# AdaLN transformer block with ALiBi attention and two local-attention MLP layers

A Trainium2 kernel in raw Bass, and a series of changes to it. Each change is traced through the code, then its result is given.

The kernel runs a modulated attention block over 2 × 1024 tokens, then two layers of windowed local attention followed by a gated MLP. Each engine has its own instruction stream, and `over_tiles` lays the stages of the local layers out as a software pipeline over 16 tiles, each stage at a fixed lag and with most buffers holding two slots picked by `t % 2`. In a local attention layer the tensor engine projects, transposes and multiplies into PSUM banks, the scalar engine copies out of PSUM and takes exponentials, the vector engine does sums, maxima and normalisation, and gpsimd does squares and inverse norms. Counting semaphores, allocated separately for each layer, order every hand-over: `need(eng, sem, count)` waits only when the count is positive. Buffers of the local layers are shared by name between the two layers, and the `before` dictionary passes semaphores from one part to the next.

## The inputs

The reference program's inputs, by name, type and shape:

~~~text
L0_attn_x: float32 [2, 1024, 128]
L0_attn_Wq: float32 [128, 1024]
L0_attn_Wk: float32 [128, 256]
L0_attn_Wv: float32 [128, 256]
L0_attn_Wo: float32 [1024, 128]
L0_ffn_wqkv: float32 [2, 128, 1536]
L0_ffn_q_scale: float32 [2, 64]
L0_ffn_k_scale: float32 [2, 64]
L0_ffn_wo: float32 [2, 512, 128]
L0_ffn_ln_g: float32 [2, 128]
L0_ffn_ln_b: float32 [2, 128]
L0_ffn_w1: float32 [2, 128, 682]
L0_ffn_b1: float32 [2, 682]
L0_ffn_w2: float32 [2, 341, 128]
L0_ffn_b2: float32 [2, 128]
L0_c: float32 [2, 128]
L0_wmod: float32 [128, 768]
~~~

## The kernel

This version passes the check below. Parts that the changes do not touch are left out, as marked.

~~~python
import math
from contextlib import ExitStack
import concourse.bass as bass
import numpy as np
from concourse import mybir
F32 = mybir.dt.float32
F32R = mybir.dt.float32r
ALU = mybir.AluOpType
ACT = mybir.ActivationFunctionType
AX_X = mybir.AxisListType.X
P = 128
B, N, D = 2, 1024, 128
TB = N // P
T = B * TB
H, KV, HD = 16, 4, 64
PAIRS = H // 2
GROUP = H // KV
HEADS = B * H
QW, KW = H * HD, KV * HD
DEPTH, FH, WIN = 2, 8, 64
INNER = FH * HD
HID = int(D * 4 * 2 / 3)
HC = -(-HID // P)
HLAST = HID - (HC - 1) * P
EPS = 1e-5
BIG = 3e38
POOL_SUMS = (0, 1, 2, 4, 6)
DVE_SUMS = (3, 5, 7)
MLP_STEP, LAYER_STEPS = T + 3, 2 * T + 2
AHEAD = 2
def shape_constants():
# ... lines 32 to 56 left out
    return {
# ... lines 58 to 61 left out
        "slope": np.tile(slopes.astype(f)[None, :], (P, B)),
        "keybias": np.tile(bias.astype(f), (1, B, 1)),
        "mask": mask,
    }
def need(eng, sem, count):
    if count > 0:
        eng.wait_ge(sem, count)
def over_tiles(stages, tiles=T):
    for step in range(tiles + max(lag for _, lag in stages)):
        for fn, lag in stages:
            if 0 <= step - lag < tiles:
                fn(step - lag, (step - lag) % 2)
def adaln_block(nc, x, wq, wk, wv, wo, f_wqkv, f_qs, f_ks, f_wo, f_lg, f_lb, f_w1, f_b1, f_w2, f_b2,
                c, wmod, ident_d, rope_d, xpos_d, far_d, slope_d, keybias_d, mask_d, out):
    qa_d = nc.dram_tensor("qa_scratch", (B, H, P, TB, P), F32, kind="Internal").ap()
    k_d = nc.dram_tensor("k_scratch", (B, KV, P, TB, P), F32, kind="Internal").ap()
    v_d = nc.dram_tensor("v_scratch", (B, KV, P, TB, HD), F32, kind="Internal").ap()
    inv_d = nc.dram_tensor("inverse_scratch", (2, N), F32, kind="Internal").ap()
    with ExitStack() as whole:
        whole.enter_context(nc.allow_non_contiguous_dma(reason="a few columns of biases"))
        def sb_in(ctx, side="left"):
            return lambda name, shape, dt=F32: ctx.enter_context(nc.sbuf_tensor(name, shape, dt, side=side))
        def sem(name):
            early_sems.append(nc.alloc_semaphore(name))
            return early_sems[-1]
        early_sems = []
        sb = sb_in(whole)
        psum = whole.enter_context(nc.psum_tensor("psum", [P, 8, 512], F32))
        def banks(a, n=1):
            return psum[:, a:a + n, :].rearrange("p b c -> p (b c)")
        X = sb("X", [P, T, D])
        XF = sb("XF", [P, T, D])
# ... lines 94 to 107 left out
        QA = sb("QA", [P, 4, N], F32R)
        KA = sb("KA", [P, 2, N], F32R)
        KB = sb("KB", [P, 2, N], F32R)
        V = sb("V", [P, 2, TB, HD])
# ... lines 112 to 119 left out
        def load_qa(sp, i, s):
            sp.dma_start(QA[:, s, :].bitcast(F32).rearrange("p (t c) -> p t c", c=P), qa_d[i // H, i % H])\
                .then_inc(ld_qa[s], 16)
# ... lines 123 to 128 left out
        with ExitStack() as ph:
# ... lines 130 to 182 left out
            def need_sent(eng, sems, count, t):
                if t >= 2:
                    eng.wait_ge(sems[(t - 2) // TB][t % 2], count * ((t - 2) % TB // 2 + 1))
# ... lines 186 to 192 left out
            NTR = (H + KV) // 4
            with nc.Block() as block:
                @block.sync
                def _(sp):
                    sp.dma_start(cT[:, :], c.rearrange("b d -> d b")).then_inc(ld_c, 16)
                    sp.dma_start(wmod_sb[:, :], wmod).then_inc(ld_mod, 16)
                    sp.dma_start(X[:, 0:TB, :], x[0].rearrange("(t p) d -> p t d", p=P)).then_inc(ld_x[0], 16)
                    sp.dma_start(ident[:, :], ident_d).then_inc(ld_ident, 16)
                    sp.dma_start(w_sb[:, 0:QW], wq).then_inc(ld_w, 16)
                    sp.dma_start(w_sb[:, QW:QW + KW], wk).then_inc(ld_w, 16)
# ... lines 203 to 205 left out
                    def late(dst, src):
                        sp.dma_start(dst, src).then_inc(loaded_late, 16)
                        late_loads.append(1)
# ... lines 209 to 245 left out
                def _(pool):
                    def ln_rstd(t, s):
                        need(pool, ln_step, 2 * t + 2)
                        need(pool, xn_done, t - 1)
                        pool.tensor_scalar(var_eps[:, s, :], mv[:, s, 1:2], EPS, None, ALU.add).then_inc(eps_done, 1)
                        need(pool, eps_done, t + 1)
                        pool.tensor_tensor(rstd[:, s, :], var_eps[:, s, :], minus_half[:, 0:1], ALU.pow).then_inc(rstd_done, 1)
                    def sin_part(t, s):
                        pool.wait_ge(ld_rope, 16)
                        need(pool, raw_done, t + 1)
                        need(pool, sum_done, 2 * (t - 1))
                        sin = rope[:, t % TB, 1, :][:, None, :].to_broadcast([P, H + KV, HD])
                        pool.tensor_tensor(t2[:, s], raw[:, s], sin, ALU.mult).then_inc(sin_done, 1)
                    pool.memset(minus_half[:, :], -0.5).then_inc(half_set, 1)
                    pool.wait_ge(half_set, 1)
                    over_tiles([(ln_rstd, 0), (sin_part, 2)])
                @block.scalar
                def _(act):
                    act.wait_ge(ld_c, 16)
                    act.activation(ec[:, :], cT[:, :], ACT.Exp, scale=-1.0).then_inc(ec_done, 1)
                    def modulate(t, s):
                        need(act, xT_done, t + 1)
                        if t == 0:
                            act.wait_ge(mod_step, 2)
                        need(act, qkv_done, t - 1)
                        act.activation(hT[:, s, :], ps_x, ACT.Identity, bias=cols[:, t // TB, 0:1],
                                       scale=cols[:, t // TB, 1:2]).then_inc(hT_done, 1)
                    def take_v(t, s):
                        need(act, qkv_done, t + 1)
                        need_sent(act, v_out, 16, t)
                        act.activation(v_sb[:, s, :], ps_v, ACT.Copy).then_inc(v_copied, 1)
                    def take_raw(t, s):
                        need(act, qkv_done, t + 1)
                        need(act, cos_done, t - 1)
                        need(act, sin_done, t - 1)
                        act.activation(raw[:, s], ps_qk, ACT.Copy).then_inc(raw_done, 1)
                    def take_transposed(t, s):
                        need_sent(act, t_out, 48, t)
                        for g in range(NTR):
                            need(act, tr_done, NTR * t + g + 1)
                            act.activation(tT[:, s, 4 * g:4 * g + 4, :].rearrange("p h c -> p (h c)"),
                                           banks(4 + (NTR * t + g) % 3), ACT.Copy).then_inc(tr_copied, 1)
                    def high_parts(t, s):
                        need(act, sum_done, 2 * t + 2)
                        need(act, tr_done, NTR * (t - 1))
                        act.activation(qs_[:, s, :, 0:HD], qk[:, s, 0:H, :], ACT.Copy, scale=HD ** -0.5)\
                            .then_inc(high_done, 1)
                        act.activation(ks_[:, s, :, 0:HD], qk[:, s, H:, :], ACT.Copy).then_inc(high_done, 1)
                    over_tiles([(high_parts, 4), (take_raw, 2), (take_v, 2), (modulate, 1), (take_transposed, 5)])
                @block.vector
                def _(dve):
                    dve.wait_ge(ec_done, 1)
                    dve.tensor_scalar(ec[:, :], ec[:, :], 1.0, None, ALU.add).then_inc(silu_step, 1)
                    dve.wait_ge(silu_step, 1)
                    dve.wait_ge(ld_c, 16)
                    dve.reciprocal(ec[:, :], ec[:, :]).then_inc(silu_step, 1)
                    dve.wait_ge(silu_step, 2)
                    dve.tensor_tensor(silu[:, :], cT[:, :], ec[:, :], ALU.mult).then_inc(silu_step, 1)
                    dve.wait_ge(silu_step, 3)
                    for b in range(B):
                        dve.tensor_copy(silu_wide[:, b, :], silu[:, b:b + 1].to_broadcast([P, P])).then_inc(wide_done, 1)
                    dve.wait_ge(mod_mm, 1)
                    mod_ps = banks(7)[:, 0:6 * B].rearrange("p (m b) -> p m b", b=B)
                    dve.tensor_copy(cols[:, :, 0], mod_ps[:, 0, :]).then_inc(mod_step, 1)
                    dve.tensor_scalar(cols[:, :, 1], mod_ps[:, 1, :], 1.0, None, ALU.add).then_inc(mod_step, 1)
                    def make_rows(b, s):
                        dve.wait_ge(mod_mm, 2 + b)
                        ps = banks(4 + b).rearrange("p (m d) -> p m d", d=D)
                        gates = ps[:, 0:4:3, :]
                        dve.tensor_scalar(guard[:, b, 0, :, :], gates, 0.0, 2.0, ALU.is_ge, ALU.mult)\
                            .then_inc(const_step, 1)
                        dve.tensor_scalar(guard[:, b, 1, :, :], gates, 0.25, None, ALU.max).then_inc(const_step, 1)
                        dve.wait_ge(const_step, 2 + 3 * b)
                        dve.scalar_tensor_tensor(guard[:, b, 1, :, :], gates, -1.0, guard[:, b, 1, :, :],
                                                 ALU.mult, ALU.max).then_inc(const_step, 1)
                        dve.wait_ge(const_step, 3 + 3 * b)
                        dve.scalar_tensor_tensor(rows[:, b, 0:4:3, :], guard[:, b, 0, :, :], -1.0,
# ... lines 323 to 339 left out
                    def cos_part(t, s):
                        dve.wait_ge(ld_rope, 16)
                        need(dve, raw_done, t + 1)
                        need(dve, sum_done, 2 * t)
                        cos = rope[:, t % TB, 0, :][:, None, :].to_broadcast([P, H + KV, HD])
                        dve.tensor_tensor(t1[:, :, :], raw[:, s], cos, ALU.mult).then_inc(cos_done, 1)
# ... lines 346 to 366 left out
                def _(pe):
                    pe.wait_ge(ld_mod, 16)
                    pe.wait_ge(silu_step, 3)
                    for m in range(6):
                        last = pe.matmul(banks(7)[:, B * m:B * m + B], wmod_sb[:, m * D:(m + 1) * D],
                                         silu[:, :], start=True, stop=True)
                    last.then_inc(mod_mm, 1)
                    pe.wait_ge(wide_done, B)
                    for b in range(B):
                        pe.matmul(banks(4 + b), silu_wide[:, b, :], wmod_sb[:, 2 * D:6 * D], start=True, stop=True)\
                            .then_inc(mod_mm, 1)
                    pe.wait_ge(ld_ident, 16)
                    pe.wait_ge(mod_step, 2)
                    def x_transposed(t, s):
                        need(pe, xn_done, t + 1)
                        need(pe, hT_done, t)
                        pe.transpose(ps_x, xn[:, s, :], ident[:, :]).then_inc(xT_done, 1)
                    def project(t, s):
                        pe.wait_ge(ld_w, 48)
                        need(pe, hT_done, t + 1)
                        need(pe, raw_done, t)
                        need(pe, v_copied, t)
                        for n in range(2):
                            pe.matmul(banks(n), hT[:, s, :], w_sb[:, n * 512:(n + 1) * 512], start=True, stop=True)
                        pe.matmul(banks(2)[:, 0:KW], hT[:, s, :], w_sb[:, QW:QW + KW], start=True, stop=True)
                        pe.matmul(ps_v, hT[:, s, :], w_sb[:, QW + KW:], start=True, stop=True).then_inc(qkv_done, 1)
                    def split_transposed(t, s):
                        pe.wait_ge(mod_step, 2 + 3 * B)
                        need(pe, low_done, 2 * t + 2)
                        for g in range(NTR):
                            need(pe, tr_copied, NTR * t + g - 2)
                            for j in range(4):
                                h = 4 * g + j
                                src = qs_[:, s, h, :] if h < H else ks_[:, s, h - H, :]
                                last = pe.transpose(banks(4 + (NTR * t + g) % 3)[:, j * P:(j + 1) * P], src.bitcast(F32),
                                                    ident[:, :])
                            last.then_inc(tr_done, 1)
                    over_tiles([(project, 2), (x_transposed, 1), (split_transposed, 5)])
# ... lines 405 to 408 left out
        ld_tab = whole.enter_context(nc.semaphore("ld_tab"))
        LD_TAB = 16 * 3
# ... lines 411 to 419 left out
        xf_done, res_step, rstd_done, eps_done, mod_step = (
            whole.enter_context(nc.semaphore(name)) for name in
            ("xf_done_o", "res_step", "rstd_done_o", "eps_done_o", "mod_step_o"))
        sb = sb_in(mid)
        OT = sb("OT", [P, B, PAIRS, TB, P])
        y = far[:, 0:2 * D].rearrange("p (s d) -> p s d", d=D)
        bn = sb("bn_o", [P, 2, 6])
        proj_done, ld_mask = (mid.enter_context(nc.semaphore(name)) for name in ("proj_done", "ld_mask"))
        EARLY = 4
        def projected(t):
            bank, n = (t // 4, t % 4) if t < TB else (2 + t % 4, (t - TB) // 4)
            return banks(bank)[:, n * D:(n + 1) * D]
# ... lines 432 to 437 left out
        def residual(dve, t):
            s = t % 2
            need(dve, proj_done, t // 4 * 4 + 4 if t < TB else t + 1)
            dve.tensor_tensor(y[:, s, :], projected(t), rows[:, t // TB, ga, :], ALU.mult).then_inc(res_step, 1)
            dve.wait_ge(res_step, 4 * t + 1)
            dve.tensor_tensor(X[:, t, :], X[:, t, :], y[:, s, :], ALU.add).then_inc(res_step, 1)
            dve.wait_ge(res_step, 4 * t + 2)
            dve.bn_stats(bn[:, s, :], X[:, t, :]).then_inc(res_step, 1)
            dve.wait_ge(res_step, 4 * t + 3)
            dve.bn_aggr(mv[:, t, :], bn[:, s, :]).then_inc(res_step, 1)
# ... lines 448 to 461 left out
        def shifted_out(dve, t):
            need(dve, mod_step, 2 * t + 2)
            dve.tensor_tensor(XF[:, t, :], xn[:, t % 2, :], rows[:, t // TB, sbr, :], ALU.add).then_inc(xf_done, 1)
        DQ = N // 4
        with ExitStack() as ph:
            sb = sb_in(ph)
            QB = sb("QB", [P, 2, N], F32R)
            alibi = sb("alibi", [P, 2, N])
            junk = sb("junk", [P, N], mybir.dt.bfloat16)
            M = sb("M", [P, 2, TB])
            mrow = sb("mrow", [TB, 2, P], F32R)
            E = sb("E", [P, 4, N])
# ... lines 474 to 500 left out
            NP, ND = len(POOL_SUMS), len(DVE_SUMS) - 1
            def scores(s):
                return banks(2 * s, 2)
            def max_bank(i, k):
                return 4 if i >= 2 else (4, 0, 2)[(TB * i + k) % 3]
            def m_bank(i):
                return 5 if i > 0 else 7
            with nc.Block() as block:
# ... lines 509 to 548 left out
                def _(pool):
                    def head(i):
                        s = i % 2
                        need(pool, den_mm, i - 1)
                        for n, k in enumerate(POOL_SUMS[1:]):
                            need(pool, exp_done, TB * i + k + 1)
                            need(pool, sum_p_done, NP * i + n)
                            first = E[:, POOL_SUMS[0], :] if n == 0 else sum_p[:, s, :]
                            pool.tensor_tensor(sum_p[:, s, :], first, E[:, k % 4, :], ALU.add)\
                                .then_inc(sum_p_done, 1)
                        need(pool, sum_d_done, ND * (i + 1))
                        need(pool, sum_p_done, NP * (i + 1) - 1)
                        pool.tensor_tensor(sum_p[:, s, :], sum_p[:, s, :], sum_d[:, s, :], ALU.add)\
                            .then_inc(sum_p_done, 1)
                    fills = ((ones[:, :], 1.0), (zero_rows, 0.0), (one_rows, 1.0))
                    for n, (dst, value) in enumerate(fills):
                        need(pool, filled, n)
                        pool.memset(dst, value).then_inc(filled, 1)
                    need_landed(pool, 1)
                    for i in range(HEADS):
                        head(i)
                    for t in range(EARLY):
                        second_rstd(pool, t)
                @block.scalar
                def _(act):
# ... lines 574 to 587 left out
                    def head(i):
                        for k in range(TB):
# ... lines 590 to 600 left out
                            kb = keybias[:, i, k:k + 1]
                            act.activation(E[:, k % 4, :], scores(k % 2), ACT.Exp, bias=kb).then_inc(exp_done, 1)
                            if k == 5 and i + 3 < HEADS:
                                alibi_row(i + 3, (i + 3) % 2)
# ... lines 605 to 617 left out
                def _(dve):
                    def max_step(i, s, k):
# ... lines 620 to 624 left out
                        dve.tensor_tensor_reduce(junk[:, :], banks(max_bank(i, k), 2), alibi[:, s, :], -1.0, BIG, ALU.add, ALU.min,
                                                 M[:, s, k:k + 1]).then_inc(max_done, 1)
                    def sum_step(i, s, n):
                        k = DVE_SUMS[n + 1]
# ... lines 629 to 632 left out
                        first = E[:, DVE_SUMS[0] % 4, :] if n == 0 else sum_d[:, s, :]
                        dve.tensor_tensor(sum_d[:, s, :], first, E[:, k % 4, :], ALU.add).then_inc(sum_d_done, 1)
                    def invert(i, half):
                        need(dve, den_taken, i + 1)
# ... lines 637 to 673 left out
                def _(pe):
# ... lines 675 to 689 left out
                    def turn_m(i, s):
                        need(pe, max_done, TB * (i + 1))
                        pe.transpose(banks(m_bank(i))[0:TB, 0:P], M[:, s, :], ident[:, :]).then_inc(m_turned, 1)
                    def qk_step(i, k, chunks=(0, 1)):
                        g = (i // GROUP) % 2
# ... lines 695 to 698 left out
                        if i == 0 and k < 2:
                            pe.wait_ge(qb_filled, 4)
                            pe.wait_ge(max_done, 2 * TB - 2 + k)
                        for ch in chunks:
                            pe.matmul(scores(k % 2)[:, ch * 512:(ch + 1) * 512], KA[:, g, k * P:(k + 1) * P],
# ... lines 704 to 707 left out
                        if 1 in chunks:
                            last.then_inc(qk_done, 1)
                    def pv_step(i, k):
                        g = (i // GROUP) % 2
# ... lines 712 to 760 left out
                    pe.wait_ge(loaded_late, 16 * len(late_loads))
                    pe.wait_ge(exp_done, TB * HEADS)
                    pe.wait_ge(o_done, 2 * H)
                    for t in range(2):
# ... lines 765 to 771 left out
        with nc.Block() as block:
            @block.sync
            def _(sp):
                sp.dma_start(mask[:, :, :], mask_d[:, 0:2, :]).then_inc(ld_mask, 16)
                for l in range(DEPTH):
                    sp.dma_start(scale_row[:, l, 0, :], f_qs[l].partition_broadcast(P)).then_inc(ld_tab, 16)
                    sp.dma_start(scale_row[:, l, 1, :], f_ks[l].partition_broadcast(P)).then_inc(ld_tab, 16)
                    sp.dma_start(xpos[:, l].rearrange("p t s q d -> p t (s q d)"),
                                 xpos_d.rearrange("(t p) s x -> p t (s x)", p=P)).then_inc(ld_tab, 16)
                    if l == 0:
                        sp.wait_ge(ld_tab, LD_TAB)
                sp.wait_ge(ld_mask, 16)
            @block.gpsimd
            def _(pool):
                for t in range(EARLY, T):
                    second_rstd(pool, t)
                    if T - TB <= t < T:
                        scale_tables(pool, 0, t - TB, t - TB + 1)
            @block.tensor
            def _(pe):
                for t in range(TB, T):
                    project_out(pe, t)
            @block.vector
            def _(dve):
                for t in range(EARLY, T):
                    residual(dve, t)
        mid.close()
        ahead.close()
        XA = fsb("XA", [P, T, D])
        XS = fsb("XS", [P, T, D // 2])
        buffers = {}
        def sb(name, shape, dt=F32):
            if name not in buffers:
                buffers[name] = fsb(name, shape, dt)
            return buffers[name]
        def new_sem(name):
            return whole.enter_context(nc.semaphore(name))
        xn = fsb("xn_o", [P, 2, D])
        def modulation(dve):
            return [(lambda t, s: shifted_out(dve, t), 1), (lambda t, s: modulate_out(dve, t), 0)]
        parts = [({"vector": modulation}, 0)]
        before = {"xf_done": xf_done}
        for l in range(DEPTH):
            att_sems, attention = local_attention(l, psum, sb, new_sem, dict(before), XF, XA, XS, ident, minus_half,
                                                  fw_qkv, fw_o, xpos[:, l], mask)
            before.update(att_sems)
            mlp_sems, mlp = gated_mlp(l, psum, sb, new_sem, dict(before), X, XF, XA, XS, ident, minus_half, fw_1,
                                      fw_2, fb_1, f_ln, rows, out, scale_tables)
            before = {**att_sems, **{name: mlp_sems[name] for name in ("gelu_done", "u_done", "xf_done")}}
            parts += [(attention, LAYER_STEPS * l + AHEAD), (mlp, LAYER_STEPS * l + MLP_STEP + AHEAD)]
        def stages(engine, handle):
            return [(fn, lag + first) for part, first in parts if engine in part for fn, lag in part[engine](handle)]
        with nc.Block() as block:
            @block.sync
            def _(sp):
                over_tiles(stages("sync", sp))
                for s in range(2):
                    sp.wait_ge(mlp_sems[f"res_out{s}"], 16 * (T // 2))
            @block.gpsimd
            def _(pool):
                over_tiles(stages("gpsimd", pool))
            @block.scalar
            def _(act):
                over_tiles(stages("scalar", act))
            @block.vector
            def _(dve):
                over_tiles(stages("vector", dve))
            @block.tensor
            def _(pe):
                over_tiles(stages("tensor", pe))
def local_attention(l, psum, sb, new_sem, before, XF, XA, XS, ident, minus_half, fw_qkv, fw_o, xpos, mask):
    def banks(a, n=1):
        return psum[:, a:a + n, :].rearrange("p b c -> p (b c)")
    sems = {}
    def sem(name):
        sems[name] = new_sem(f"{name}_a{l}")
        return sems[name]
    NH = 2 * FH
    HR = 8
    hT = sb("hT_att", [P, HR, P + 1])
    raw = sb("raw_att", [P, 2, NH, HD])
    sq = sb("sq_att", [P, NH, HD])
    ss = sb("ss_att", [P, 2, NH])
    ss_up = sb("ss_up_att", [P, 2, NH])
    rinv = sb("rinv_att", [P, 2, NH])
    t1 = sb("t1_att", [P, NH, HD])
    t2 = sb("t2_att", [P, 2, NH, HD])
    qk = sb("qk_att", [P, 2, NH, HD])
    v = sb("v_att", [P, 2, INNER])
    vp = sb("vp_att", [P, 2, INNER])
    qT = sb("qT_att", [P, 2, FH // 2, P])
    kT = sb("kT_att", [P, 2, FH // 2, WIN + P])
    S = sb("S_att", [P, 2, FH, 2 * WIN])
    nmax = sb("nmax_att", [P, 2, FH])
    E = sb("E_att", [P, 2, FH, 2 * WIN])
    den = sb("den_att", [P, 2, FH])
    den_inv = sb("den_inv_att", [P, 2, FH])
    EN = sb("EN_att", [P, 2, FH, 2 * WIN])
    ET = sb("ET_att", [P, 2, FH, P])
    oT = sb("oT_att", [P, 2, FH // 2, P])
    cleared = sem("cleared")
    x_turned = sem("x_turned")
    hT_done = sem("hT_done")
    qk_proj = sem("qk_proj")
    raw_done = sem("raw_done")
    sq_done = sem("sq_done")
    ss_done = sem("ss_done")
    up_done = sem("up_done")
    rinv_done = sem("rinv_done")
    sin_done = sem("sin_done")
    cos_done = sem("cos_done")
    sum_done = sem("sum_done")
    qk_done = sem("qk_done")
    qk_turned = sem("qk_turned")
# ... lines 886 to 903 left out
    PROJECT, NORMS, FINISH, SCORES, SOFTMAX, TURN_E, PV, OUT = 1, 2, 3, 4, 5, 6, 7, 8
    def sync(sp):
        if l == 0:
            sp.wait_ge(cleared, 1)
        def shift_v(t, s):
            need(sp, v_done, t + 1)
            need(sp, pv_done, t - 1)
            sp.dma_start(vp[0:WIN, s, :], v[WIN:P, 1 - s, :]).then_inc(vp_in[s], 16)
            sp.dma_start(vp[WIN:P, s, :], v[0:WIN, s, :]).then_inc(vp_in[s], 16)
        def shift_x(t, s):
            need(sp, xa_done, t + 1)
            sp.dma_start(XS[1:P, t, :], XA[0:P - 1, t, D // 2:D]).then_inc(xs_in[t // TB], 16)
            if t % TB > 0:
                sp.dma_start(XS[0:1, t, :], XA[P - 1:P, t - 1, D // 2:D]).then_inc(xs_in[t // TB], 16)
        return [(shift_v, TURN_E), (shift_x, OUT)]
    def gpsimd(pool):
        def square(t, s):
            need(pool, raw_done, t + 1)
            need(pool, ss_done, t)
            pool.tensor_tensor(sq[:, :, :], raw[:, s], raw[:, s], ALU.mult).then_inc(sq_done, 1)
        def sin_part(t, s):
            need(pool, sum_done, 2 * (t - 1))
            sin = xpos[:, t % TB, 1, :, :][:, :, None, :].to_broadcast([P, 2, FH, HD])
            pool.tensor_tensor(t2[:, s].rearrange("p (q h) d -> p q h d", q=2),
                               raw[:, s].rearrange("p (q h) d -> p q h d", q=2), sin, ALU.mult)\
                .then_inc(sin_done, 1)
        def inverse_norms(t, s):
            need(pool, ss_done, t + 1)
            pool.tensor_scalar(ss_up[:, s, :], ss[:, s, :], 1e-24, None, ALU.max).then_inc(up_done, 1)
            need(pool, up_done, t + 1)
            need(pool, qk_done, t - 1)
            pool.tensor_tensor(rinv[:, s, :], ss_up[:, s, :], minus_half[:, 0:NH], ALU.pow)\
                .then_inc(rinv_done, 1)
        return [(square, NORMS), (sin_part, NORMS), (inverse_norms, NORMS)]
    def scalar(act):
# ... lines 939 to 951 left out
        def take_qkT(t, s):
# ... lines 953 to 957 left out
            if l > 0 and t == 0:
                act.wait_ge(before["qkT_done"], 3 * T)
            act.activation(kT[:, s, :, 0:WIN], kT[:, 1 - s, :, P:P + WIN], ACT.Copy).then_inc(qkT_done, 1)
            need(act, qk_turned, 2 * t + 2)
            act.activation(kT[:, s, :, WIN:WIN + P], banks(4).rearrange("p (j c) -> p j c", c=P), ACT.Copy)\
                .then_inc(qkT_done, 1)
        def take_hT(t, s):
            need(act, v_proj, t - HR + 1)
            need(act, x_turned, t + 1)
            need(act, hT_done, 3 * t)
            if l > 0 and t == 0:
                act.wait_ge(before["hT_done"], 3 * T)
            act.activation(hT[HD:P, t % HR, 0:1], hT[HD:P, (t - 1) % HR, P:P + 1], ACT.Copy,
                           scale=0.0 if t % TB == 0 else 1.0).then_inc(hT_done, 1)
            act.activation(hT[0:HD, t % HR, 0:P], ps_x[0:HD, :], ACT.Copy).then_inc(hT_done, 1)
            act.activation(hT[HD:P, t % HR, 1:P + 1], ps_x[HD:P, :], ACT.Copy).then_inc(hT_done, 1)
        def exponentials(t, s):
            need(act, norm_done, t - 1)
            for h in range(FH):
                need(act, max_done, FH * t + h + 1)
                act.activation(E[:, s, h, :], S[:, s, h, :], ACT.Exp, bias=nmax[:, s, h:h + 1],
                               scale=-1.0, accum_out=den[:, s, h:h + 1]).then_inc(exp_done, 1)
        def take_raw(t, s):
            need(act, qk_proj, t + 1)
            need(act, cos_done, t - 1)
            need(act, sin_done, t - 1)
            act.activation(raw[:, s], ps_qk, ACT.Copy).then_inc(raw_done, 1)
        def take_eT(t, s):
            need(act, pv_done, t - 1)
            for n in range(2):
                need(act, e_turned, 2 * t + n + 1)
                act.activation(ET[:, s, 4 * n:4 * n + 4, :], banks(3 + n).rearrange("p (h c) -> p h c", c=P),
                               ACT.Copy).then_inc(eT_done, 1)
        return ([(take_oT, OUT), (take_v, TURN_E), (take_qkT, SCORES), (take_hT, 0),
                    (exponentials, SOFTMAX), (take_raw, PROJECT), (take_eT, TURN_E)])
    def vector(dve):
        if l == 0:
            dve.memset(kT[:, 1, :, P:P + WIN], 0.0)
            dve.memset(v[WIN:P, 1, :], 0.0)
            for b in range(B):
                dve.memset(XS[0:1, b * TB, :], 0.0)
            dve.memset(hT[HD:P, HR - 1, P:P + 1], 0.0).then_inc(cleared, 1)
        def masked_max(t, s):
            need(dve, scores_done, t + 1)
            need(dve, exp_done, FH * (t - 1))
            for h in range(FH):
                dve.tensor_tensor_reduce(S[:, s, h, :], banks(5 + h % 2)[:, (h // 2) * P:(h // 2 + 1) * P],
                                         mask[:, min(t % TB, 1), :], -1.0, BIG, ALU.add, ALU.min,
                                         nmax[:, s, h:h + 1]).then_inc(max_done, 1)
        def residual(t, s):
            need(dve, out_proj, t + 1)
            dve.wait_ge(before["xf_done"], t + 1)
            dve.tensor_tensor(XA[:, t, :], banks(2)[:, 0:D], XF[:, t, :], ALU.add).then_inc(xa_done, 1)
        def finish(t, s):
            need(dve, cos_done, t + 1)
            need(dve, sin_done, t + 1)
            need(dve, qk_turned, 2 * (t - 1))
            m = HD // 2
            dve.tensor_tensor(qk[:, s, :, 0:m], t1[:, :, 0:m], t2[:, s, :, m:HD], ALU.add).then_inc(sum_done, 1)
            dve.tensor_tensor(qk[:, s, :, m:HD], t1[:, :, m:HD], t2[:, s, :, 0:m], ALU.add).then_inc(sum_done, 1)
            need(dve, sum_done, 2 * (t + 1))
            need(dve, rinv_done, t + 1)
            dve.tensor_tensor(qk[:, s], qk[:, s], rinv[:, s, :][:, :, None].to_broadcast([P, NH, HD]),
                              ALU.mult).then_inc(qk_done, 1)
        def square_sums(t, s):
            need(dve, sq_done, t + 1)
            need(dve, up_done, t - 1)
            dve.tensor_reduce(ss[:, s, :], sq[:, :, :], AX_X, ALU.add).then_inc(ss_done, 1)
        def cos_part(t, s):
            need(dve, raw_done, t + 1)
            need(dve, sum_done, 2 * t)
            cos = xpos[:, t % TB, 0, :, :][:, :, None, :].to_broadcast([P, 2, FH, HD])
            dve.tensor_tensor(t1[:, :, :].rearrange("p (q h) d -> p q h d", q=2),
                              raw[:, s].rearrange("p (q h) d -> p q h d", q=2), cos, ALU.mult)\
                .then_inc(cos_done, 1)
        def normalise(t, s):
            need(dve, exp_done, FH * (t + 1))
            need(dve, norm_done, t - 1)
            dve.reciprocal(den_inv[:, s, :], den[:, s, :]).then_inc(inv_done, 1)
            need(dve, inv_done, t + 1)
            need(dve, e_turned, 2 * (t - 1))
            dve.tensor_tensor(EN[:, s, :, :], E[:, s, :, :],
                              den_inv[:, s, :][:, :, None].to_broadcast([P, FH, 2 * WIN]), ALU.mult)\
                .then_inc(norm_done, 1)
        return ([(masked_max, SOFTMAX), (residual, OUT), (finish, FINISH), (square_sums, NORMS),
                    (cos_part, NORMS), (normalise, SOFTMAX)])
    def tensor(pe):
        def turn_qk(t, s):
            need(pe, qk_done, t + 1)
            if l > 0 and t == 0:
                pe.wait_ge(before["gelu_done"], HC * T)
                pe.wait_ge(before["u_done"], HC * T)
            need(pe, qkT_done, 3 * t)
            for n in range(2):
# ... lines 1052 to 1060 left out
            for j in range(FH // 2):
                last = pe.matmul(banks(2)[:, 0:D], oT[:, s, j, :], fw_o[:, l, j, :], start=(j == 0),
                                 stop=(j == FH // 2 - 1))
            last.then_inc(out_proj, 1)
        def turn_x(t, s):
            pe.wait_ge(before["xf_done"], t + 1)
            need(pe, hT_done, 3 * t)
            need(pe, oT_done, t - OUT + 1)
            pe.transpose(ps_x, XF[:, t, :], ident[:, :]).then_inc(x_turned, 1)
        def project_qk(t, s):
            need(pe, hT_done, 3 * (t + 1))
            need(pe, raw_done, t)
            for n in range(2):
                last = pe.matmul(banks(n), hT[:, t % HR, 0:P], fw_qkv[:, l, n * INNER:(n + 1) * INNER],
                                 start=True, stop=True)
            last.then_inc(qk_proj, 1)
        def multiply_qk(t, s):
            need(pe, qkT_done, 3 * (t + 1))
            need(pe, max_done, FH * t)
            for h in range(FH):
                a = HD * (h % 2)
                for w in range(2):
                    last = pe.matmul(banks(5 + h % 2)[WIN * w:WIN * w + WIN, (h // 2) * P:(h // 2 + 1) * P],
                                     qT[a:a + HD, s, h // 2, WIN * w:WIN * w + WIN],
                                     kT[a:a + HD, s, h // 2, WIN * w:WIN * w + 2 * WIN],
                                     start=True, stop=True)
            last.then_inc(scores_done, 1)
        def turn_e(t, s):
            need(pe, norm_done, t + 1)
            need(pe, qkT_done, 3 * min(t + TURN_E - SCORES + 1, T))
            need(pe, eT_done, 2 * t)
            for n in range(2):
                for j in range(4):
                    last = pe.transpose(banks(3 + n)[:, j * P:(j + 1) * P], EN[:, s, 4 * n + j, :], ident[:, :])
                last.then_inc(e_turned, 1)
        def multiply_v(t, s):
            need(pe, vp_in[s], 32 * (t // 2 + 1))
            need(pe, hT_done, 3 * min(t + PV + 1, T))
# ... lines 1099 to 1107 left out
        def project_v(t, s):
            need(pe, v_done, t)
            need(pe, xa_done, t - (OUT - SOFTMAX) + 1)
            if l > 0 and t == 0:
                pe.wait_ge(before["xf_done"], T)
            pe.matmul(banks(2), hT[:, t % HR, 0:P], fw_qkv[:, l, 2 * INNER:3 * INNER], start=True, stop=True)\
                .then_inc(v_proj, 1)
# ... lines 1115 to 1117 left out
def gated_mlp(l, psum, sb, new_sem, before, X, XF, XA, XS, ident, minus_half, fw_1, fw_2, fb_1, f_ln, rows, out,
              scale_tables):
    def banks(a, n=1):
        return psum[:, a:a + n, :].rearrange("p b c -> p (b c)")
    sems = {}
    def sem(name):
        sems[name] = new_sem(f"{name}_m{l}")
        return sems[name]
# ... lines 1126 to 1136 left out
    def ps_x(s):
        return banks(3 + 2 * s)[:, HC * P:(HC + 1) * P]
# ... lines 1139 to 1154 left out
    def sync(sp):
        def store(t, s):
            need(sp, res_done, t + 1)
            sp.dma_start(out[t // TB, bass.ts(t % TB, P), :], res[:, s, :]).then_inc(res_out[s], 16)
        return [(store, 6)] if last_layer else []
    def gpsimd(pool):
        def ln_rstd(t, s):
            need(pool, ln_step, 3 * t + 3)
            need(pool, xn_done, 2 * (t - 1))
            pool.tensor_scalar(var_eps[:, s, :], mv[:, s, 1:2], EPS, None, ALU.add).then_inc(eps_done, 1)
            need(pool, eps_done, t + 1)
            pool.tensor_tensor(rstd[:, s, :], var_eps[:, s, :], minus_half[:, 0:1], ALU.pow).then_inc(rstd_done, 1)
        def tables(t, s):
            if not last_layer and t < TB:
                scale_tables(pool, l + 1, t, t + 1)
        def result(t, s):
            need(pool, xf_done, t + 1)
            pool.tensor_tensor(y[:, s, :], XF[:, t, :], rows[:, t // TB, 3, :], ALU.mult).then_inc(y_done, 1)
            need(pool, y_done, t + 1)
            need(pool, res_out[s], 16 * (t // 2))
            pool.tensor_tensor(res[:, s, :], y[:, s, :], X[:, t, :], ALU.add).then_inc(res_done, 1)
        return [(ln_rstd, 0), (result, 6) if last_layer else (tables, 0)]
    def scalar(act):
        def take_hT(t, s):
            need(act, x_turned, t + 1)
            need(act, w1_mm, 2 * (t - 1))
            act.activation(hT[:, s, :], ps_x(s), ACT.Identity, bias=f_ln[:, l, 1:2],
                           scale=f_ln[:, l, 0:1]).then_inc(hT_done, 1)
        def gelu(t, s):
            need(act, w1_mm, 2 * t + 1)
            need(act, u_done, HC * (t - 1))
            for j, n in enumerate(width):
                act.activation(gate[0:n, s, j, :], banks(3 + 2 * s)[0:n, j * P:(j + 1) * P], ACT.Gelu,
                               bias=fb_1[0:n, l, 1, j:j + 1]).then_inc(gelu_done, 1)
        return [(gelu, 3), (take_hT, 2)]
    def vector(dve):
# ... lines 1191 to 1193 left out
        def ln_stats(t, s):
            need(dve, xn_done, 2 * (t - 1))
            dve.wait_ge(before["xa_done"], t + 1)
            dve.wait_ge(before[f"xs_in{t // TB}"], 16 * (2 * TB - 1))
            dve.bn_stats(bn[:, s, 0, :], XA[:, t, 0:D // 2]).then_inc(ln_step, 1)
            dve.bn_stats(bn[:, s, 1, :], XS[:, t, :]).then_inc(ln_step, 1)
            dve.wait_ge(ln_step, 3 * t + 2)
            dve.bn_aggr(mv[:, s, :], bn[:, s, :, :].rearrange("p a b -> p (a b)")).then_inc(ln_step, 1)
        def ln_apply(t, s):
            need(dve, rstd_done, t + 1)
            need(dve, x_turned, t - 1)
            for n, src in enumerate((XA[:, t, 0:D // 2], XS[:, t, :])):
                dve.tensor_scalar(xn[:, s, n * (D // 2):(n + 1) * (D // 2)], src, mv[:, s, 0:1], rstd[:, s, :],
                                  ALU.subtract, ALU.mult).then_inc(xn_done, 1)
        def gated(t, s):
            need(dve, w1_mm, 2 * t + 2)
# ... lines 1210 to 1216 left out
                    .then_inc(u_done, 1)
        def residual(t, s):
            need(dve, w2_mm, t + 1)
            dve.tensor_tensor(XF[:, t, :], banks(2)[:, 0:D], XA[:, t, :], ALU.add).then_inc(xf_done, 1)
        return [(gated, 4), (ln_apply, 2), (ln_stats, 0), (residual, 5)]
    def tensor(pe):
        def turn_x(t, s):
            need(pe, xn_done, 2 * (t + 1))
            need(pe, hT_done, t - 1)
            need(pe, gelu_done, HC * (t - 1))
            if t < 2:
                pe.wait_ge(before["eT_done"], 2 * T)
                pe.wait_ge(before["max_done"], FH * T)
            pe.transpose(ps_x(s), xn[:, s, :], ident[:, :]).then_inc(x_turned, 1)
        def hidden(t, s):
            need(pe, hT_done, t + 1)
            for m in range(2):
                need(pe, u_done if m else gelu_done, HC * (t - 1))
                off = 0 if m else HID
                for j, n in enumerate(width):
                    last = pe.matmul(banks(3 + 2 * s + m)[0:n, j * P:(j + 1) * P],
                                     fw_1[:, l, off + j * P:off + j * P + n], hT[:, s, :],
                                     start=True, stop=True)
                last.then_inc(w1_mm, 1)
        def project(t, s):
            need(pe, u_done, HC * (t + 1))
            need(pe, xf_done, t)
            if t == 0:
                pe.wait_ge(before["xa_done"], T)
            for j, n in enumerate(width):
                rows_in = n + (j == HC - 1)
                last = pe.matmul(banks(2)[:, 0:D], act_in[0:rows_in, s, j, :], fw_2[0:rows_in, l, j, :],
                                 start=(j == 0), stop=(j == HC - 1))
            last.then_inc(w2_mm, 1)
        return [(project, 5), (hidden, 3), (turn_x, 2)]
    return sems, {"sync": sync, "gpsimd": gpsimd, "scalar": scalar, "vector": vector, "tensor": tensor}
_INS = ['L0_attn_x', 'L0_attn_Wq', 'L0_attn_Wk', 'L0_attn_Wv', 'L0_attn_Wo', 'L0_ffn_wqkv', 'L0_ffn_q_scale',
        'L0_ffn_k_scale', 'L0_ffn_wo', 'L0_ffn_ln_g', 'L0_ffn_ln_b', 'L0_ffn_w1', 'L0_ffn_b1', 'L0_ffn_w2',
        'L0_ffn_b2', 'L0_c', 'L0_wmod']
_OUTS = [((B, N, D), 'float32')]
def kernel(**inputs):
    import concourse.bacc as bacc
    from concourse.bass_utils import run_bass_kernel_spmd
    nc = bacc.Bacc("TRN2", target_bir_lowering=False, num_devices=1)
    arrays, args = {}, []
    given = {name: np.ascontiguousarray(inputs[name]) for name in _INS} | shape_constants()
    for name, a in given.items():
        arrays[f"in_{name}_dram"] = a
        args.append(nc.dram_tensor(f"in_{name}_dram", a.shape, mybir.dt.from_np(a.dtype), kind="ExternalInput").ap())
    for i, (shape, dtype) in enumerate(_OUTS):
        args.append(nc.dram_tensor(f"out_{i}_dram", shape, mybir.dt.from_np(np.dtype(dtype)),
                                   kind="ExternalOutput").ap())
    adaln_block(nc, *args)
    r = run_bass_kernel_spmd(nc, [arrays], core_ids=[0])
    return r.results[0]["out_0_dram"]
~~~

## The check

Each version is built for the chip and then run in the instruction-level simulator with its race detector on. The run must end, and the outputs must be finite and agree with the reference within bounds. A version can fail by a data race (a PSUM bank conflict among them), a semaphore race, a deadlock, NaN or inf, wrong values, a read of memory that it has not written, or a refusal by the build. The simulator fills memory that was never written with NaN and refuses most reads of bytes that still belong to an earlier tile.

## Change 1, to the kernel above

~~~diff
--- before.py
+++ after.py
@@ -5,6 +5,7 @@
 from concourse import mybir
 F32 = mybir.dt.float32
 F32R = mybir.dt.float32r
+BF16 = mybir.dt.bfloat16
 ALU = mybir.AluOpType
 ACT = mybir.ActivationFunctionType
 AX_X = mybir.AxisListType.X
@@ -798,6 +799,8 @@
         mid.close()
         ahead.close()
         XA = fsb("XA", [P, T, D])
+        mask_b = fsb("mask_b", [P, 2, 2 * WIN], BF16)
+        ident_b = fsb("ident_b", [P, P], BF16)
         XS = fsb("XS", [P, T, D // 2])
         buffers = {}
         def sb(name, shape, dt=F32):
@@ -813,7 +816,7 @@
         before = {"xf_done": xf_done}
         for l in range(DEPTH):
             att_sems, attention = local_attention(l, psum, sb, new_sem, dict(before), XF, XA, XS, ident, minus_half,
-                                                  fw_qkv, fw_o, xpos[:, l], mask)
+                                                  fw_qkv, fw_o, xpos[:, l], mask, mask_b, ident_b)
             before.update(att_sems)
             mlp_sems, mlp = gated_mlp(l, psum, sb, new_sem, dict(before), X, XF, XA, XS, ident, minus_half, fw_1,
                                       fw_2, fb_1, f_ln, rows, out, scale_tables)
@@ -839,7 +842,8 @@
             @block.tensor
             def _(pe):
                 over_tiles(stages("tensor", pe))
-def local_attention(l, psum, sb, new_sem, before, XF, XA, XS, ident, minus_half, fw_qkv, fw_o, xpos, mask):
+def local_attention(l, psum, sb, new_sem, before, XF, XA, XS, ident, minus_half, fw_qkv, fw_o, xpos, mask, mask_b,
+                    ident_b):
     def banks(a, n=1):
         return psum[:, a:a + n, :].rearrange("p b c -> p (b c)")
     sems = {}
@@ -861,7 +865,6 @@
     vp = sb("vp_att", [P, 2, INNER])
     qT = sb("qT_att", [P, 2, FH // 2, P])
     kT = sb("kT_att", [P, 2, FH // 2, WIN + P])
-    S = sb("S_att", [P, 2, FH, 2 * WIN])
     nmax = sb("nmax_att", [P, 2, FH])
     E = sb("E_att", [P, 2, FH, 2 * WIN])
     den = sb("den_att", [P, 2, FH])
@@ -870,6 +873,7 @@
     ET = sb("ET_att", [P, 2, FH, P])
     oT = sb("oT_att", [P, 2, FH // 2, P])
     cleared = sem("cleared")
+    narrowed = sem("narrowed")
     x_turned = sem("x_turned")
     hT_done = sem("hT_done")
     qk_proj = sem("qk_proj")
@@ -973,10 +977,11 @@
             act.activation(hT[HD:P, t % HR, 1:P + 1], ps_x[HD:P, :], ACT.Copy).then_inc(hT_done, 1)
         def exponentials(t, s):
             need(act, norm_done, t - 1)
+            need(act, max_done, t + 1)
             for h in range(FH):
-                need(act, max_done, FH * t + h + 1)
-                act.activation(E[:, s, h, :], S[:, s, h, :], ACT.Exp, bias=nmax[:, s, h:h + 1],
-                               scale=-1.0, accum_out=den[:, s, h:h + 1]).then_inc(exp_done, 1)
+                n = h % 2 * (FH // 2) + h // 2
+                act.activation(E[:, s, h, :], banks(5 + h % 2)[:, (h // 2) * P:(h // 2 + 1) * P], ACT.Exp,
+                               bias=nmax[:, s, n:n + 1], accum_out=den[:, s, h:h + 1]).then_inc(exp_done, 1)
         def take_raw(t, s):
             need(act, qk_proj, t + 1)
             need(act, cos_done, t - 1)
@@ -997,13 +1002,13 @@
             for b in range(B):
                 dve.memset(XS[0:1, b * TB, :], 0.0)
             dve.memset(hT[HD:P, HR - 1, P:P + 1], 0.0).then_inc(cleared, 1)
+            dve.tensor_copy(mask_b[:, :, :], mask[:, :, :]).then_inc(narrowed, 1)
+            dve.tensor_copy(ident_b[:, :], ident[:, :]).then_inc(narrowed, 1)
         def masked_max(t, s):
             need(dve, scores_done, t + 1)
             need(dve, exp_done, FH * (t - 1))
-            for h in range(FH):
-                dve.tensor_tensor_reduce(S[:, s, h, :], banks(5 + h % 2)[:, (h // 2) * P:(h // 2 + 1) * P],
-                                         mask[:, min(t % TB, 1), :], -1.0, BIG, ALU.add, ALU.min,
-                                         nmax[:, s, h:h + 1]).then_inc(max_done, 1)
+            dve.tensor_reduce(nmax[:, s, :], banks(5, 2).rearrange("p (h c) -> p h c", c=P), AX_X, ALU.max,
+                              negate=True).then_inc(max_done, 1)
         def residual(t, s):
             need(dve, out_proj, t + 1)
             dve.wait_ge(before["xf_done"], t + 1)
@@ -1028,7 +1033,7 @@
             need(dve, sum_done, 2 * t)
             cos = xpos[:, t % TB, 0, :, :][:, :, None, :].to_broadcast([P, 2, FH, HD])
             dve.tensor_tensor(t1[:, :, :].rearrange("p (q h) d -> p q h d", q=2),
-                              raw[:, s].rearrange("p (q h) d -> p q h d", q=2), cos, ALU.mult)\
+                              ps_qk.rearrange("p (q h) d -> p q h d", q=2), cos, ALU.mult)\
                 .then_inc(cos_done, 1)
         def normalise(t, s):
             need(dve, exp_done, FH * (t + 1))
@@ -1070,6 +1075,7 @@
         def project_qk(t, s):
             need(pe, hT_done, 3 * (t + 1))
             need(pe, raw_done, t)
+            need(pe, cos_done, t)
             for n in range(2):
                 last = pe.matmul(banks(n), hT[:, t % HR, 0:P], fw_qkv[:, l, n * INNER:(n + 1) * INNER],
                                  start=True, stop=True)
@@ -1257,7 +1263,7 @@
 def kernel(**inputs):
     import concourse.bacc as bacc
     from concourse.bass_utils import run_bass_kernel_spmd
-    nc = bacc.Bacc("TRN2", target_bir_lowering=False, num_devices=1)
+    nc = bacc.Bacc("TRN2", target_bir_lowering=False, num_devices=1, dynamic_dma_scratch_size=1024)
     arrays, args = {}, []
     given = {name: np.ascontiguousarray(inputs[name]) for name in _INS} | shape_constants()
     for name, a in given.items():
~~~

The change drops S, has masked_max and exponentials read the scores straight from PSUM with one max_done increment per tile, makes cos_part read ps_qk, adds mask_b and ident_b, and sets a DMA scratch size. Two things are to be checked: whether the mask enters the scores before masked_max reads them, and whether every wait on max_done asks for a count its increments reach.

multiply_qk issues 16 score matmuls per tile, each with `start=True, stop=True` and with only qT and kT as operands. masked_max is now one `dve.tensor_reduce` over `banks(5, 2)`, and exponentials reads the same two banks. The vector engine fills mask_b and ident_b, but none of these three stages takes either as an operand. The scores therefore reach the maximum and the exponent unmasked, which is a fault of values that only a finished run could show.

masked_max increments max_done once per tile, and exponentials asks for `t + 1`, which fits. multiply_qk still has `need(pe, max_done, FH * t)`: 0 at t = 0, so tile 0 passes, and 8 at t = 1. masked_max(0) raises max_done to 1. The second increment belongs to masked_max(1), which first waits for scores_done at 2. That count comes from the last matmul of multiply_qk(1), which stands behind the wait for 8. With max_done at 1 and scores_done at 1 the tensor and vector engines wait on each other for ever. This circle closes at tile 1, before any output is compared.

Verdict: it deadlocks.

Result: the version deadlocked.

~~~text
DeadlockException: Deadlock detected!
simulate(): machine quiescent with 43 timeline(s) still parked — deadlock:
  core 0 I-10088: parked on SemWait { wait: SyncWait { sync_type: semaphore, id: 124, ant_name: Some("v_proj_a0"), wait_mode: sem_ge_imm, wait_value: Some(1), wait_reg: None }, receive_overhead_ns: 8 }
  core 0 I-10090: parked on DeviceAcquire { device: Engine { engine: Activation, component: WAIT_STAGE }, role: OTHER, parts: DeviceParts { mask: 65535, mode: 0 } }
  core 0 I-11590: parked on SemWait { wait: SyncWait { sync_type: semaphore, id: 117, ant_name: Some("scores_done_a0"), wait_mode: sem_ge_imm, wait_value: Some(2), wait_reg: None }, receive_overhead_ns: 7 }
  core 0 I-11593: parked on DeviceAcquire { device: Engine { engine: DVE, component: WAIT_STAGE }, role: OTHER, parts: DeviceParts { mask: 65535, mode: 0 } }
[cut]
~~~

## Change 2, to the kernel above

~~~diff
--- before.py
+++ after.py
@@ -5,6 +5,7 @@
 from concourse import mybir
 F32 = mybir.dt.float32
 F32R = mybir.dt.float32r
+BF16 = mybir.dt.bfloat16
 ALU = mybir.AluOpType
 ACT = mybir.ActivationFunctionType
 AX_X = mybir.AxisListType.X
@@ -798,6 +799,8 @@
         mid.close()
         ahead.close()
         XA = fsb("XA", [P, T, D])
+        mask_b = fsb("mask_b", [P, 2, 2 * WIN], BF16)
+        ident_b = fsb("ident_b", [P, P], BF16)
         XS = fsb("XS", [P, T, D // 2])
         buffers = {}
         def sb(name, shape, dt=F32):
@@ -813,7 +816,7 @@
         before = {"xf_done": xf_done}
         for l in range(DEPTH):
             att_sems, attention = local_attention(l, psum, sb, new_sem, dict(before), XF, XA, XS, ident, minus_half,
-                                                  fw_qkv, fw_o, xpos[:, l], mask)
+                                                  fw_qkv, fw_o, xpos[:, l], mask, mask_b, ident_b)
             before.update(att_sems)
             mlp_sems, mlp = gated_mlp(l, psum, sb, new_sem, dict(before), X, XF, XA, XS, ident, minus_half, fw_1,
                                       fw_2, fb_1, f_ln, rows, out, scale_tables)
@@ -839,7 +842,8 @@
             @block.tensor
             def _(pe):
                 over_tiles(stages("tensor", pe))
-def local_attention(l, psum, sb, new_sem, before, XF, XA, XS, ident, minus_half, fw_qkv, fw_o, xpos, mask):
+def local_attention(l, psum, sb, new_sem, before, XF, XA, XS, ident, minus_half, fw_qkv, fw_o, xpos, mask, mask_b,
+                    ident_b):
     def banks(a, n=1):
         return psum[:, a:a + n, :].rearrange("p b c -> p (b c)")
     sems = {}
@@ -861,7 +865,6 @@
     vp = sb("vp_att", [P, 2, INNER])
     qT = sb("qT_att", [P, 2, FH // 2, P])
     kT = sb("kT_att", [P, 2, FH // 2, WIN + P])
-    S = sb("S_att", [P, 2, FH, 2 * WIN])
     nmax = sb("nmax_att", [P, 2, FH])
     E = sb("E_att", [P, 2, FH, 2 * WIN])
     den = sb("den_att", [P, 2, FH])
@@ -870,6 +873,7 @@
     ET = sb("ET_att", [P, 2, FH, P])
     oT = sb("oT_att", [P, 2, FH // 2, P])
     cleared = sem("cleared")
+    narrowed = sem("narrowed")
     x_turned = sem("x_turned")
     hT_done = sem("hT_done")
     qk_proj = sem("qk_proj")
@@ -973,10 +977,11 @@
             act.activation(hT[HD:P, t % HR, 1:P + 1], ps_x[HD:P, :], ACT.Copy).then_inc(hT_done, 1)
         def exponentials(t, s):
             need(act, norm_done, t - 1)
+            need(act, max_done, t + 1)
             for h in range(FH):
-                need(act, max_done, FH * t + h + 1)
-                act.activation(E[:, s, h, :], S[:, s, h, :], ACT.Exp, bias=nmax[:, s, h:h + 1],
-                               scale=-1.0, accum_out=den[:, s, h:h + 1]).then_inc(exp_done, 1)
+                n = h % 2 * (FH // 2) + h // 2
+                act.activation(E[:, s, h, :], banks(5 + h % 2)[:, (h // 2) * P:(h // 2 + 1) * P], ACT.Exp,
+                               bias=nmax[:, s, n:n + 1], accum_out=den[:, s, h:h + 1]).then_inc(exp_done, 1)
         def take_raw(t, s):
             need(act, qk_proj, t + 1)
             need(act, cos_done, t - 1)
@@ -997,13 +1002,13 @@
             for b in range(B):
                 dve.memset(XS[0:1, b * TB, :], 0.0)
             dve.memset(hT[HD:P, HR - 1, P:P + 1], 0.0).then_inc(cleared, 1)
+            dve.tensor_copy(mask_b[:, :, :], mask[:, :, :]).then_inc(narrowed, 1)
+            dve.tensor_copy(ident_b[:, :], ident[:, :]).then_inc(narrowed, 1)
         def masked_max(t, s):
             need(dve, scores_done, t + 1)
             need(dve, exp_done, FH * (t - 1))
-            for h in range(FH):
-                dve.tensor_tensor_reduce(S[:, s, h, :], banks(5 + h % 2)[:, (h // 2) * P:(h // 2 + 1) * P],
-                                         mask[:, min(t % TB, 1), :], -1.0, BIG, ALU.add, ALU.min,
-                                         nmax[:, s, h:h + 1]).then_inc(max_done, 1)
+            dve.tensor_reduce(nmax[:, s, :], banks(5, 2).rearrange("p (h c) -> p h c", c=P), AX_X, ALU.max,
+                              negate=True).then_inc(max_done, 1)
         def residual(t, s):
             need(dve, out_proj, t + 1)
             dve.wait_ge(before["xf_done"], t + 1)
@@ -1028,7 +1033,7 @@
             need(dve, sum_done, 2 * t)
             cos = xpos[:, t % TB, 0, :, :][:, :, None, :].to_broadcast([P, 2, FH, HD])
             dve.tensor_tensor(t1[:, :, :].rearrange("p (q h) d -> p q h d", q=2),
-                              raw[:, s].rearrange("p (q h) d -> p q h d", q=2), cos, ALU.mult)\
+                              ps_qk.rearrange("p (q h) d -> p q h d", q=2), cos, ALU.mult)\
                 .then_inc(cos_done, 1)
         def normalise(t, s):
             need(dve, exp_done, FH * (t + 1))
@@ -1070,20 +1075,27 @@
         def project_qk(t, s):
             need(pe, hT_done, 3 * (t + 1))
             need(pe, raw_done, t)
+            need(pe, cos_done, t)
             for n in range(2):
                 last = pe.matmul(banks(n), hT[:, t % HR, 0:P], fw_qkv[:, l, n * INNER:(n + 1) * INNER],
                                  start=True, stop=True)
             last.then_inc(qk_proj, 1)
         def multiply_qk(t, s):
             need(pe, qkT_done, 3 * (t + 1))
-            need(pe, max_done, FH * t)
+            need(pe, exp_done, FH * t)
+            if l == 0 and t == 0:
+                pe.wait_ge(narrowed, 2)
+            for n in range(2):
+                pe.matmul(banks(5 + n).rearrange("p (h c) -> p h c", c=P), ident_b[:, :],
+                          mask_b[:, min(t % TB, 1), :][:, None, :].to_broadcast([P, FH // 2, P]),
+                          start=True, stop=True)
             for h in range(FH):
                 a = HD * (h % 2)
                 for w in range(2):
                     last = pe.matmul(banks(5 + h % 2)[WIN * w:WIN * w + WIN, (h // 2) * P:(h // 2 + 1) * P],
                                      qT[a:a + HD, s, h // 2, WIN * w:WIN * w + WIN],
                                      kT[a:a + HD, s, h // 2, WIN * w:WIN * w + 2 * WIN],
-                                     start=True, stop=True)
+                                     start=False, stop=True, skip_group_check=True)
             last.then_inc(scores_done, 1)
         def turn_e(t, s):
             need(pe, norm_done, t + 1)
@@ -1226,7 +1238,7 @@
             need(pe, gelu_done, HC * (t - 1))
             if t < 2:
                 pe.wait_ge(before["eT_done"], 2 * T)
-                pe.wait_ge(before["max_done"], FH * T)
+                pe.wait_ge(before["exp_done"], FH * T)
             pe.transpose(ps_x(s), xn[:, s, :], ident[:, :]).then_inc(x_turned, 1)
         def hidden(t, s):
             need(pe, hT_done, t + 1)
~~~

The change drops S, puts the mask into PSUM with a bf16 matmul, accumulates scores onto it, and lets masked_max, exponentials and cos_part read PSUM directly. Two things are to be checked: whether every start=False matmul in multiply_qk adds onto the mask in its own columns, and whether the exp_done waits in multiply_qk and gated_mlp's turn_x keep banks 5 and 6 intact until exponentials has read them.

Per tile, two matmuls with `start=True, stop=True` multiply ident_b by mask_b broadcast to 4 × 128 columns, so each writes all 128 partitions and 512 columns of one bank. For the very first of them `pe.wait_ge(narrowed, 2)` covers both bf16 copies. The PSUM page of the Trainium skill says that such a start clears has_written bits in its own bank only, that a write sets them, that a matmul without the flag adds where they are set, and that matmuls complete in program order. The 16 `start=False` matmuls follow: 2 banks × 4 column blocks × 2 partition halves, each block hit once. Each adds its scores onto the mask in its own columns.

exponentials increments exp_done 8 times per tile, after waiting for max_done at `t + 1`. `need(pe, exp_done, FH * t)` thus holds tile t's mask matmuls until masked_max and all 8 exponentials of tile t - 1 have read the banks. gated_mlp's turn_x(0) and turn_x(1) wait for `FH * T` = 128 = 8 × 16, hidden(0), which writes banks 3 and 4, is queued behind the first of them, and hidden(1), which writes 5 and 6, behind both. Both banks stay intact until read.

Verdict: it passes the check.

Result: the version passed the check.

## Change 3, on top of change 2

~~~diff
--- before.py
+++ after.py
@@ -1095,7 +1095,7 @@
                     last = pe.matmul(banks(5 + h % 2)[WIN * w:WIN * w + WIN, (h // 2) * P:(h // 2 + 1) * P],
                                      qT[a:a + HD, s, h // 2, WIN * w:WIN * w + WIN],
                                      kT[a:a + HD, s, h // 2, WIN * w:WIN * w + 2 * WIN],
-                                     start=False, stop=True, skip_group_check=True)
+                                     start=False, stop=h >= FH - 2, skip_group_check=True)
             last.then_inc(scores_done, 1)
         def turn_e(t, s):
             need(pe, norm_done, t + 1)
~~~

The change sets stop in multiply_qk's score matmuls only for the last two heads instead of for every head. Two things are to be checked: whether h >= FH - 2 covers the last matmul into each written part of banks 5 and 6, and whether the earlier heads' columns may be read by masked_max and exponentials when their own matmuls carry no stop.

FH is 8, so `stop=h >= FH - 2` is true for h = 6 and h = 7. Head 6 writes bank 5 and head 7 writes bank 6, both at columns 384 to 511, and `for w in range(2)` gives each of them partitions 0-63 and 64-127. Heads run in ascending order, so in each bank and each partition half the last matmul issued is one that carries stop. All four parts are covered.

Columns 0 to 383 of each bank receive heads 0 to 5, now with stop false. The group on those columns was opened by the mask matmul, which covers all 512 columns with `start=True, stop=True` and so closes it itself. The score matmuls open nothing, as `skip_group_check=True`, by its name, takes them out of the check on groups. On the chip, the PSUM page of the Trainium skill states that last_mm has no observable effect. The sums are unchanged, and the readers still wait: masked_max for scores_done, incremented by head 7's final matmul, and exponentials for max_done. Reading the earlier columns is legal and ordered.

Verdict: it passes the check.

Result: the version passed the check.

## Change 4, on top of change 2

~~~diff
--- before.py
+++ after.py
@@ -1026,8 +1026,11 @@
                               ALU.mult).then_inc(qk_done, 1)
         def square_sums(t, s):
             need(dve, sq_done, t + 1)
-            need(dve, up_done, t - 1)
             dve.tensor_reduce(ss[:, s, :], sq[:, :, :], AX_X, ALU.add).then_inc(ss_done, 1)
+        def inverse_norms(t, s):
+            need(dve, ss_done, t + 1)
+            need(dve, qk_done, t - 1)
+            dve.tensor_scalar(rinv[:, s, :], ss[:, s, :], 1e-24, -0.5, ALU.max, ALU.pow).then_inc(rinv_done, 1)
         def cos_part(t, s):
             need(dve, raw_done, t + 1)
             need(dve, sum_done, 2 * t)
~~~

The change removes the up_done wait from square_sums and defines an inverse_norms function inside vector that computes rinv from ss in one instruction. Two things are to be checked: whether the stage lists returned by gpsimd and vector produce rinv and rinv_done exactly once per tile, and whether every read of an ss slot is ordered before square_sums writes that slot again.

gpsimd still returns `[(square, NORMS), (sin_part, NORMS), (inverse_norms, NORMS)]`, and its inverse_norms writes rinv with one increment of rinv_done per tile. The list that vector returns names masked_max, residual, finish, square_sums, cos_part and normalise. The new inverse_norms in vector is in neither list, so it is defined and never called. rinv and rinv_done are produced once per tile, by gpsimd alone.

square_sums(t) overwrites the ss slot that gpsimd's inverse_norms(t - 2) read. That read increments up_done, and the same function then executes `need(pool, up_done, t + 1)`, which for tile t - 2 holds gpsimd's own stream until up_done is t - 1. square(t) comes later in that stream, whose queue the Trainium skill's PSUM page calls strict FIFO. Its increment brings sq_done to t + 1, which square_sums(t) awaits through `need(dve, sq_done, t + 1)`. The read of the slot has therefore finished before the write. Layer 1's square(0) likewise follows layer 0's last inverse_norms in the same stream, so the shared buffer is safe there too.

Verdict: it passes the check.

Result: the version passed the check.

## Change 5, on top of change 2

~~~diff
--- before.py
+++ after.py
@@ -1026,7 +1026,7 @@
                               ALU.mult).then_inc(qk_done, 1)
         def square_sums(t, s):
             need(dve, sq_done, t + 1)
-            need(dve, up_done, t - 1)
+            need(dve, rinv_done, t - 1)
             dve.tensor_reduce(ss[:, s, :], sq[:, :, :], AX_X, ALU.add).then_inc(ss_done, 1)
         def cos_part(t, s):
             need(dve, raw_done, t + 1)
~~~

The change makes square_sums wait on rinv_done, where it waited on up_done, before it writes its slot of ss. Two things are to be checked: whether rinv_done at t - 1 implies that gpsimd's read of the same ss slot has finished, and whether the waits among square_sums, inverse_norms and finish on ss_done, rinv_done and qk_done form no cycle.

In gpsimd's inverse_norms the first instruction reads `ss[:, s, :]` and increments up_done. The second, the pow that increments rinv_done, is issued only after `need(pool, up_done, t + 1)`. square_sums(t) reuses the slot of tile t - 2, for which that wait asks for t - 1. When rinv_done reaches t - 1, the pow of tile t - 2 has completed, and the ss read before it completed before the pow was issued. The slot is free.

square_sums(t) now depends on inverse_norms(t - 2). That stage needs ss_done at t - 1, from square_sums(t - 2), and qk_done at t - 3, from finish(t - 4). finish(t - 4) needs rinv_done at t - 3, from inverse_norms(t - 4). No edge leads to a higher tile, and the two that stay within a tile run one way, from finish to inverse_norms and from inverse_norms to square_sums, so no cycle forms. With FINISH = 3 and NORMS = 2, the vector list runs finish(t - 1) just before square_sums(t) in one step, and finish(t - 1) has already waited for rinv_done at t. The new wait for t - 1 is met whenever it is reached.

Verdict: it passes the check.

Result: the version passed the check.
